# A change to a kernel

A Trainium2 kernel in raw Bass. Each change is traced through the code before it is run; then its result is given, and at the end why.

## The inputs

From the reference program:

~~~python
kernel_name = 'mk_cond_seq_d4_seqx_r4_3f8c28'
~~~

The reference program's inputs, by name, type and shape:

~~~text
x: float32 [64, 64, 256]
cond_1024: float32 [64, 256]
mask_BxS_bk1: bool [64, 64]
L0_cond_norm1_w: float32 [256]
L0_cond_film1_w: float32 [256, 512]
L0_cond_film1_b: float32 [512]
L0_cond_q_w: float32 [256, 256]
L0_cond_q_b: float32 [256]
L0_cond_k_w: float32 [256, 256]
L0_cond_k_b: float32 [256]
L0_cond_v_w: float32 [256, 256]
L0_cond_v_b: float32 [256]
L0_cond_proj_w: float32 [256, 256]
L0_cond_proj_b: float32 [256]
L0_cond_norm2_w: float32 [256]
L0_cond_film2_w: float32 [256, 512]
L0_cond_film2_b: float32 [512]
L0_cond_mlp_w1: float32 [256, 1024]
L0_cond_mlp_b1: float32 [1024]
L0_cond_mlp_w2: float32 [1024, 256]
L0_cond_mlp_b2: float32 [256]
L1_cond_g1: float32 [256]
L1_cond_g2: float32 [256]
L1_cond_w_qkv: float32 [256, 768]
L1_cond_b_qkv: float32 [768]
L1_cond_w_ao: float32 [256, 256]
L1_cond_b_ao: float32 [256]
L1_cond_w_fc: float32 [256, 2048]
L1_cond_b_fc: float32 [2048]
L1_cond_w_fo: float32 [1024, 256]
L1_cond_b_fo: float32 [256]
L1_cond_w_t1: float32 [256, 512]
L1_cond_b_t1: float32 [512]
L1_cond_w_t2: float32 [256, 1024]
L1_cond_b_t2: float32 [1024]
L2_cond_W_mod: float32 [256, 1536]
L2_cond_b_mod: float32 [1536]
L2_cond_W_qkv: float32 [256, 3072]
L2_cond_W_out: float32 [1024, 256]
L2_cond_b_out: float32 [256]
L2_cond_W1: float32 [256, 1024]
L2_cond_b1: float32 [1024]
L2_cond_W2: float32 [1024, 256]
L2_cond_b2: float32 [256]
L3_cond_qkv_w: float32 [768, 256]
L3_cond_qkv_b: float32 [768]
L3_cond_proj_w: float32 [256, 256]
L3_cond_proj_b: float32 [256]
L3_cond_fc1_w: float32 [1024, 256]
L3_cond_fc1_b: float32 [1024]
L3_cond_fc2_w: float32 [256, 1024]
L3_cond_fc2_b: float32 [256]
L3_cond_ada_w: float32 [1536, 256]
L3_cond_ada_b: float32 [1536]
~~~

## The kernel

This version passes the check below. Parts that the changes do not touch are left out, as marked.

~~~python
from contextlib import ExitStack
import numpy as np
import concourse.bass as bass
from concourse import mybir
ALU = mybir.AluOpType
ACT = mybir.ActivationFunctionType
AX = mybir.AxisListType
F32 = mybir.dt.float32
F32R = mybir.dt.float32r
U8 = mybir.dt.uint8
P = 128
S = 64
D = 256
DC = D // P
BLK = 512
SEQ = BLK // S
TILES = BLK // P
PAIRS = 8
HID = 8
HW = 17
MASKED = 4e9
CREDIT = 2
PHASES = [(kind, layer) for layer in range(4) for kind in ("attn", "mlp")]
UP = {("attn", 0): DC * 768, ("mlp", 0): DC * 1024, ("attn", 1): DC * 1280, ("mlp", 1): DC * 2048,
      ("attn", 2): DC * 3072, ("mlp", 2): DC * 1024, ("attn", 3): DC * 768, ("mlp", 3): DC * 1024}
DOWN = {(kind, layer): (8 if kind == "mlp" or layer == 2 else 2) * D for kind, layer in PHASES}
EPS = (1e-6, float(np.finfo(np.float32).eps), 1e-5, 1e-6)
SCORE_SCALE = (1 / 16, 1 / 4, 1 / 8, 1 / 4)
MOD = {("attn", 0): (0, 2, None), ("mlp", 0): (4, 6, None), ("attn", 1): (10, 8, None), ("mlp", 1): (14, 12, None),
       ("attn", 2): (18, 16, 20), ("mlp", 2): (24, 22, 26), ("attn", 3): (30, 28, 32), ("mlp", 3): (36, 34, 38)}
MODS = 40
MOD_COLS = {"film": DC * 1024, "t1": DC * 512, "mod2": DC * 1536, "mod3": DC * 1536, "t2": DC * 1024}
VEC = {}
# ... lines 34 to 40 left out
VECS = sum(n for _, n in VEC.values())
def order_of(kind, layer):
    prev = lambda s, k=0: (s, k, -1)
    own = lambda s, k=0: (s, k, 0)
    nxt = lambda s, k=0: (s, k, 1)
# ... lines 46 to 48 left out
                own("up", 6), own("down", 4), nxt("split"), own("up", 7), own("down", 5), own("down", 6),
                nxt("up", 0), own("down", 7), nxt("up", 1)]
    if layer == 0:
        return [own("scores"), nxt("stats"), own("v", 0), own("even_out"), nxt("norm"), own("v", 1), prev("proj"),
                nxt("turn"), own("probs_t"), nxt("split"), prev("back"), nxt("q", 0), own("pv"),
                own("share"), nxt("q", 1), nxt("k", 0), nxt("k", 1)]
    if layer in (1, 3):
        return [own("scores", 0), prev("probs_t", 7), own("q", 1), own("q_out", 1), prev("pv", 6), own("share"), own("scores", 1), own("probs_t", 0), own("v", 0), prev("pv", 7), own("v_out", 0), own("v", 1), own("v_out", 1), nxt("stats"), own("scores", 2), own("probs_t", 1), prev("merge"), own("k", 1), own("k_out", 1), own("pv", 0), nxt("norm"), own("scores", 3), own("probs_t", 2), prev("proj"), own("pv", 1), nxt("turn"), own("scores", 4), own("probs_t", 3), prev("back"), own("pv", 2), nxt("split"), own("scores", 5), own("probs_t", 4), own("pv", 3), nxt("k", 0), nxt("k_out", 0), own("scores", 6), own("probs_t", 5), own("pv", 4), nxt("q", 0), nxt("q_out", 0), own("scores", 7), own("probs_t", 6), own("pv", 5)]
    body = [prev("even_out", 7), own("scores", 0), own("q", 1), prev("pv", 6), own("k", 1), prev("pv2", 6),
            prev("probs_t", 7), own("v", 0), prev("proj", 5), prev("pv", 7), own("v", 1), prev("pv2", 7),
            own("even_out", 0), own("scores", 1), own("v", 2), own("v", 3), prev("proj", 6), own("probs_t", 0),
            own("q", 2), own("share"), own("k", 2), own("v", 4), prev("proj", 7), own("v", 5), own("v", 6),
            prev("back"), own("v", 7)]
    for p in range(2, PAIRS):
        body += [own("even_out", p - 1), own("scores", p)]
        if p < 7:
            body += [own("q", p + 1), own("pv", p - 2), own("k", p + 1), own("pv2", p - 2), own("probs_t", p - 1)]
        else:
            body += [own("pv", 5), nxt("q", 0), own("pv2", 5), nxt("k", 0), own("probs_t", 6)]
        body += {3: [nxt("stats")], 4: [nxt("norm")], 6: [nxt("turn"), nxt("split")]}.get(p, [])
        body += [own("proj", p - 3)] if p >= 3 else []
    return body
TABLE_AFTER = [("v", 0), ("v", 1), ("proj", 0), ("back", 0), ("pv", 0), ("share", 0)]
TABLE_BANKS = (3, 5)
W0_PARTS = 4
def fills_of(kind, layer):
    body = order_of(kind, layer)
    fills = [("turn", 0), ("turn", 1)]
    for off in (1, 0, -1):
        for s, k, o in body:
            if o == off and s in ("q", "k", "v"):
                fills += [(s, k)] * (2 if layer == 1 and s != "v" else 1)
    return fills
def counts_of(kind, layer):
    c = dict(stats_raw=1, stats=1, mean_sq=1 if layer < 2 else 0, rstd_in=1, rstd=1, normed=1, eps_added=1, modded=2,
             h_hi=2, h=2, out_rows=2, x_done=1)
    if kind == "mlp":
        n = HID * (2 if layer == 1 else 1)
        c.update({"a_full0": 1, "a_full1": 1, "a_free0": 1, "a_free1": 1,
                  "s_full0": n // 2, "s_full1": n // 2, "s_free0": n // 2, "s_free1": n // 2,
                  "hid32": HID, "hid_hi": HID, "hid": HID, "down": HID, "gate_in": HID if layer == 1 else 0,
                  "back": 1})
        return c
    fills = {0: 8, 1: 12, 2: 26, 3: 8}[layer] // 2
    c.update({"a_full0": fills, "a_full1": fills, "a_free0": fills, "a_free1": fills})
    n = 1 if layer == 0 else PAIRS
    c.update({"s_full0": n - n // 2, "s_full1": n // 2, "s_free0": n - n // 2, "s_free1": n // 2,
              "row_max": n, "shifted": n * (2 if layer == 0 else 1), "probs": n, "t_full": n, "probs_t": n})
    if layer in (0, 2):
        c.update(row_sum=n, row_inv=n, even=n)
    if layer == 0:
        c.update(q=2, k=2, v=2, w_full=3, w_free=1, att_hi=2, att=2)
    if layer in (1, 3):
        c.update(o_full=n, o_inv=n // 2, o_free=n // 2, q=2 * 2, k=4 * 2, v=2 * 2, q32=2, w_full=3, w_free=1, att_hi=2, att=2)
    if layer == 1:
        c.update(rot_a=4, rot_b=4, k32=2)
    if layer == 3:
        c.update(masked=n)
    if layer == 2:
        c.update(q=n, k=n, v=8, pv1=n, o_full=n, o_free=n, att_hi=n, att=n, proj=n, w_full=1)
    return c
NAMES = sorted({name for ph in PHASES for name in counts_of(*ph)})
def build(nc, x_in, cond_in, mask_k_in, mask_q_in, vec_in, modw_in, weights_in, out, phases=len(PHASES)):
    batch = cond_in.shape[2]
    blocks = batch // SEQ
    tiles = blocks * TILES
    before = {name: [0] for name in NAMES}
    for ph in range(len(PHASES)):
        for name in NAMES:
            before[name].append(before[name][-1] + blocks * counts_of(*PHASES[ph]).get(name, 0))
    def n_at(name, ph, b, k):
        return b * counts_of(*PHASES[ph]).get(name, 0) + (CREDIT + before[name][ph] + k)
    with ExitStack() as ctx:
        sem = {name: ctx.enter_context(nc.semaphore(name)) for name in NAMES}
        x_loaded = ctx.enter_context(nc.semaphore("x_loaded"))
        vec_loaded = ctx.enter_context(nc.semaphore("vec_loaded"))
        modw_loaded = {name: ctx.enter_context(nc.semaphore(f"modw_{name}_loaded")) for name in MOD_COLS}
        w0_staged = ctx.enter_context(nc.semaphore("w0_staged"))
        w0_hi_done = ctx.enter_context(nc.semaphore("w0_hi_done"))
        w0_ready = ctx.enter_context(nc.semaphore("w0_ready"))
        t1_ready = ctx.enter_context(nc.semaphore("t1_ready"))
        mask_loaded = ctx.enter_context(nc.semaphore("mask_loaded"))
        w_staged = ctx.enter_context(nc.semaphore("w_staged"))
        w_hi_done = ctx.enter_context(nc.semaphore("w_hi_done"))
        w_ready = ctx.enter_context(nc.semaphore("w_ready"))
        consts_ready = ctx.enter_context(nc.semaphore("consts_ready"))
        prepared = ctx.enter_context(nc.semaphore("prepared"))
        mask_made = ctx.enter_context(nc.semaphore("mask_made"))
        mod_mm = ctx.enter_context(nc.semaphore("mod_mm"))
        mod_act = ctx.enter_context(nc.semaphore("mod_act"))
        mod_dve = ctx.enter_context(nc.semaphore("mod_dve"))
        waits_passed = ctx.enter_context(nc.semaphore("waits_passed"))
        stored = ctx.enter_context(nc.semaphore("stored"))
        at = [nc.sbuf_base + (-nc.sbuf_base) % 32]
        def place(name, shape, dt, where=None):
            size = int(np.prod(shape[1:])) * (1 if dt == U8 else 4)
            size += -size % 32
            offset = at[0] if where is None else where
            if where is None:
                at[0] += size
            assert offset + size <= nc.sbuf_usable_end, (name, offset, size)
            return nc.alloc_sbuf_tensor_at(name, shape, dt, offset=offset)
        xres = place("xres", [P, tiles, D], F32)
# ... lines 152 to 154 left out
        hm = place("hm", [P, DC, BLK], F32)
        h_hi = place("h_hi", [P, DC, BLK], F32R)
        h_lo = place("h_lo", [P, DC, BLK], F32R)
# ... lines 158 to 166 left out
        sm = place("sm", [P, 2, SEQ], F32)
        ri = place("ri", [P, 2, SEQ], F32)
        mask_q8 = place("mask_q8", [P, batch], U8)
        work = at[0]
        pb = place("pb", [P, 2, BLK], F32)
        pt = place("pt", [P, 2, BLK], F32)
        at_hi = place("at_hi", [P, 2, BLK], F32R)
# ... lines 174 to 184 left out
        w_hi, w_lo = [], []
        for ph, (kind, layer) in enumerate(PHASES):
# ... lines 187 to 195 left out
        on = place("on", [P, SEQ, P], F32, free + 8192 + 16384 + 8704)
# ... lines 197 to 206 left out
        w0_staged_sb = place("w0_staged_sb", [P, UP["attn", 0] + DOWN["attn", 0]], F32, free)
# ... lines 208 to 211 left out
        psum = ctx.enter_context(nc.psum_tensor("psum", [P, 8, 512], F32))
        A_BANK, S_BANK, T_BANK, O_BANK, W_BANK = 0, 2, 4, 5, 6
        acc_a = [psum[:, A_BANK + i, :] for i in range(2)]
        scores = [psum[:, S_BANK + i, :] for i in range(2)]
# ... lines 216 to 219 left out
        def col(name, k=0, n=1):
            o = VEC[name][0] + k
            return vec[:, o:o + n]
        ident = col("ident", 0, P)
        def by_seq(ap):
            return ap.rearrange("p (b k) -> p b k", k=S)
        def over_tokens(per_seq):
            return per_seq.unsqueeze(2).to_broadcast([per_seq.shape[0], per_seq.shape[1], S])
        def modulation(slot, c, b):
            return over_tokens(mod[:, slot + c, bass.ds(b * SEQ, SEQ)])
        def run_phases(stage_of, engine, before_loop=None):
            orders = [order_of(*key) for key in PHASES[:phases]]
            def stages(ph, offset):
                return [(s, k) for s, k, off in orders[ph] if off == offset]
# ... lines 234 to 262 left out
        def shares_before(ph):
            return sum((UP[PHASES[q]] + DOWN[PHASES[q]]) // part_of(q, blocks) for q in range(1, ph))
        def pool_helps(ph):
            return PHASES[ph] in (("attn", 1), ("attn", 3))
        def is_first(b):
            return isinstance(b, int) and b == 0
        def a_slot(ph, s, k):
            return fills_of(*PHASES[ph]).index((s, k))
        def rotation(ph, s, k):
            fills = [f for f in fills_of(*PHASES[ph])[2::2] if f[0] in ("q", "k")]
            return fills.index((s, k)) + 1
        def wait_alone(eng, semaphore, value):
            eng.wait_ge(semaphore, value)
            eng.sem_inc(waits_passed, 1)
        def last_h_reader(ph, b):
            kind, layer = PHASES[ph - 1 if ph and is_first(b) else ph]
            name = "a_full1" if kind == "attn" else "s_full0" if layer == 1 else "s_full1"
            return sem[name], n_at(name, ph, b, 0)
        block = ctx.enter_context(nc.Block())
        @block.sync
        def _(sp):
# ... lines 284 to 287 left out
            for name, cols in MOD_COLS.items():
                modw_src[name] = modw_in[:, o:o + cols]
                o += cols
            sp.dma_start(cond[:, :, :], cond_in).then_inc(vec_loaded, 16)
            sp.dma_start(vec[:, :], vec_in).then_inc(vec_loaded, 16)
            sp.dma_start(modw["film"][:, :], modw_src["film"]).then_inc(modw_loaded["film"], 16)
            sp.dma_start(xres[:, 0:TILES, :], x_src[:, 0:TILES, :]).then_inc(x_loaded, 16)
            sp.dma_start(w0_staged_sb[:, :], weights_in[0]).then_inc(w0_staged, 16)
            sp.dma_start(xres[:, TILES:tiles, :], x_src[:, TILES:tiles, :]).then_inc(x_loaded, 16)
            if phases > 1:
                sp.dma_start(stage[:, 0:part_of(1, blocks)], weights_in[1][:, 0:part_of(1, blocks)]).then_inc(w_staged, 16)
            for name in ("t1", "mod2", "t2", "mod3"):
                sp.dma_start(modw[name][:, :], modw_src[name]).then_inc(modw_loaded[name], 16)
            sp.dma_start(mask_q8[:, :], mask_q_in).then_inc(mask_loaded, 16)
            for ph in range(1, phases):
                cols = (UP[PHASES[ph]] + DOWN[PHASES[ph]]) // blocks
                parts = -(-cols // 1024)
                part = cols // parts
                if ph == 6:
                    sp.wait_ge(sem["x_done"], n_at("x_done", 5, 0, 1))
                    sp.dma_start(mask_k8[:, :], mask_k_in.partition_broadcast(P)).then_inc(mask_loaded, 16)
                for i in range(blocks * parts):
                    n = shares_before(ph) + i
                    if n == 0:
                        continue
                    sp.wait_ge(w_ready, n)
                    sp.dma_start(stage[:, 0:part], weights_in[ph][:, i * part:(i + 1) * part]).then_inc(w_staged, 16)
            last = phases - 1
            with sp.Fori(0, blocks) as b:
                sp.wait_ge(sem["x_done"], n_at("x_done", last, b, 1 + 1))
# ... lines 318 to 321 left out
        def _(pe):
            def mod_product(name, rhs, bank, first, n_out):
                for m in range(n_out):
                    dst = psum[:, bank, m * batch:(m + 1) * batch]
                    for kc in range(DC):
                        w = kc * (MOD_COLS[name] // DC) + (first + m) * P
                        ins = nc.tensor.matmul(dst, modw[name][:, w:w + P], rhs[:, kc, :], start=kc == 0, stop=kc == DC - 1)
                ins.then_inc(mod_mm, 1)
# ... lines 330 to 332 left out
            def table_part(n):
                if n == 0:
                    pe.wait_ge(modw_loaded["t1"], 16)
                    mod_product("t1", cond, TABLE_BANKS[0], 0, 4)
                elif n == 1:
                    pe.wait_ge(mod_act, 1)
                    pe.wait_ge(modw_loaded["mod2"], 16)
                    mod_product("mod2", cond_silu, TABLE_BANKS[1], 0, 8)
                elif n == 2:
                    pe.wait_ge(t1_ready, 2)
                    pe.wait_ge(modw_loaded["t2"], 16)
                    mod_product("t2", t1_h, TABLE_BANKS[0], 0, 8)
                elif n == 3:
                    pe.wait_ge(mod_dve, 2)
                    mod_product("mod2", cond_silu, TABLE_BANKS[1], 8, 4)
                elif n == 4:
                    pe.wait_ge(mod_dve, 3)
                    pe.wait_ge(modw_loaded["mod3"], 16)
                    mod_product("mod3", cond_silu, TABLE_BANKS[0], 0, 8)
                else:
                    pe.wait_ge(mod_dve, 4)
                    mod_product("mod3", cond_silu, TABLE_BANKS[1], 8, 4)
            def weight(ph, part, kc, o, n=P):
                key = PHASES[ph]
                if part == "up":
                    c = kc * (UP[key] // DC) + o
                else:
                    c = UP[key] + kc * D + o
                return w_hi[ph][:, c:c + n], w_lo[ph][:, c:c + n]
            def project(dst, pairs, start=True, stop=True):
                for j, ((s_hi, s_lo), (m_hi, m_lo)) in enumerate(pairs):
                    nc.tensor.matmul(dst, s_lo, m_hi, start=start and j == 0, stop=False)
                    nc.tensor.matmul(dst, s_hi, m_lo, start=False, stop=False)
                    ins = nc.tensor.matmul(dst, s_hi, m_hi, start=False, stop=stop and j == len(pairs) - 1)
                return ins
            def fill_a(ph, b, n):
                pe.wait_ge(sem[f"a_free{n % 2}"], n_at(f"a_free{n % 2}", ph, b, n // 2))
                return acc_a[n % 2]
            def up_rows(ph, b, n, o):
                ins = project(fill_a(ph, b, n), [(weight(ph, "up", kc, o), (h_hi[:, kc, :], h_lo[:, kc, :]))
                                                 for kc in range(DC)])
                ins.then_inc(sem[f"a_full{n % 2}"], 1)
            def stage_of(ph, s, k, b):
# ... lines 376 to 387 left out
                    pe.wait_ge(sem["x_done"], n_at("x_done", ph, 0, 1))
# ... lines 389 to 445 left out
                                                   kx[:, c, 2 * j + g, :, :], start=True, stop=True)
                    ins.then_inc(sem[f"s_full{slot}"], 1)
                elif s == "probs_t":
                    ready = "even" if layer in (0, 2) else "probs"
                    pe.wait_ge(sem[ready], n_at(ready, ph, b, k + 1))
                    pe.wait_ge(sem["probs_t"], n_at("probs_t", ph, b, k))
                    for t in range(TILES):
                        ins = nc.tensor.transpose(probs_tp[:, t * P:(t + 1) * P], pb[:, slot, t * P:(t + 1) * P], ident)
                    ins.then_inc(sem["t_full"], 1)
                elif s == "pv" and layer == 0:
                    pe.wait_ge(sem["probs_t"], n_at("probs_t", ph, b, 1))
                    pe.wait_ge(sem["v"], n_at("v", ph, b, 2))
                    pe.wait_ge(sem["x_done"], n_at("x_done", ph, b, 1))
                    for m in range(DC):
                        for t in range(TILES):
# ... lines 461 to 463 left out
                elif s == "pv" and layer in (1, 3):
                    pe.wait_ge(sem["probs_t"], n_at("probs_t", ph, b, k + 1))
                    pe.wait_ge(sem["v"], n_at("v", ph, b, 4))
                    if slot == 0:
# ... lines 468 to 479 left out
                        pe.wait_ge(sem["probs_t"], n_at("probs_t", ph, b, k + 1))
# ... lines 481 to 495 left out
                    pe.wait_ge(sem["x_done"], n_at("x_done", ph, b, 1))
# ... lines 497 to 502 left out
                        pe.wait_ge(sem["x_done"], n_at("x_done", ph, b, 1))
# ... lines 504 to 506 left out
                    ins.then_inc(sem["proj"], 1)
# ... lines 508 to 536 left out
                        pe.wait_ge(sem["x_done"], n_at("x_done", ph, b, 1))
# ... lines 538 to 542 left out
                    ins.then_inc(sem["back" if kind == "mlp" else "w_full"], 1)
            pe.wait_ge(sem["x_done"], n_at("x_done", 0, 0, 1))
# ... lines 545 to 552 left out
            def table_part(n):
                if n == 0:
                    nc.scalar.activation(cond_silu[:, :, :], cond[:, :, :], ACT.Silu).then_inc(mod_act, 1)
                    act.wait_ge(mod_mm, 2)
                    for kc in range(DC):
                        nc.scalar.activation(t1_g[:, kc, :], psum[:, TABLE_BANKS[0], (2 + kc) * batch:(3 + kc) * batch],
                                             ACT.Silu, bias=col("t1_b", 2 + kc)).then_inc(mod_act, 1)
# ... lines 560 to 570 left out
                        nc.scalar.activation(h_hi[:, m, :], hm[:, m, :], ACT.Copy).then_inc(sem["h_hi"], 1)
# ... lines 572 to 641 left out
                                ins.then_inc(sem["probs"], 1)
# ... lines 643 to 645 left out
                                             scale=SCORE_SCALE[layer]).then_inc(sem["probs"], 1)
# ... lines 647 to 652 left out
                    nc.scalar.activation(pt[:, slot, :], probs_tp, ACT.Copy).then_inc(sem["probs_t"], 1)
# ... lines 654 to 665 left out
                    act.wait_ge(sem["proj"], n_at("proj", ph, b, k - 1))
# ... lines 667 to 691 left out
                    act.wait_ge(sem["back"], n_at("back", ph, b, 0))
# ... lines 693 to 697 left out
        def _(dve):
            dve.wait_ge(vec_loaded, 32)
            def mod_bias(slots, first, n):
                nc.vector.tensor_tensor(mod[:, first:first + n, :],
                                        slots.rearrange("p (n b) -> p n b", b=batch)[:, 0:n, :],
                                        col("mod_b", first, n).unsqueeze(2).to_broadcast([P, n, batch]),
                                        ALU.add).then_inc(mod_dve, 1)
            def mod_scale(slot, norm):
                for c in range(DC):
                    ap = mod[:, slot + c, :]
                    if norm is None:
                        nc.vector.tensor_scalar(ap, ap, 1.0, None, ALU.add).then_inc(consts_ready, 1)
                    else:
                        nc.vector.tensor_scalar(ap, ap, 1.0, col("norm", norm + c), ALU.add, ALU.mult).then_inc(consts_ready, 1)
            for layer in range(4):
                nc.vector.memset(eps_t[:, layer, :], EPS[layer]).then_inc(consts_ready, 1)
            nc.vector.memset(half_t[:, :], -0.5).then_inc(consts_ready, 1)
            nc.vector.memset(pb[:, :, :], 0.0).then_inc(consts_ready, 1)
            full = 8 * batch
            dve.wait_ge(mod_mm, 1)
            mod_bias(psum[:, 0, 0:full], 0, 8)
            dve.wait_ge(mod_dve, 1)
            for ph, norm in ((0, 0), (1, 2)):
                mod_scale(MOD[PHASES[ph]][0], norm)
            dve.wait_ge(consts_ready, 6 + 4)
            dve.sem_inc(sem["x_done"], 1)
            part = w0_staged_sb.shape[1] // W0_PARTS
            for n in range(W0_PARTS):
                where = slice(n * part, (n + 1) * part)
                dve.wait_ge(w0_hi_done, n + 1)
                nc.vector.tensor_tensor(w_lo[0][:, where], w0_staged_sb[:, where], w_hi[0][:, where].bitcast(F32),
                                        ALU.subtract).then_inc(w0_ready, 1)
            def table_part(n):
                first, second = (psum[:, bank, 0:full] for bank in TABLE_BANKS)
                if n == 0:
                    dve.wait_ge(mod_act, 3)
                    for kc in range(DC):
                        nc.vector.scalar_tensor_tensor(t1_h[:, kc, :], first[:, kc * batch:(kc + 1) * batch], col("t1_b", kc),
                                                       t1_g[:, kc, :], ALU.add, ALU.mult).then_inc(t1_ready, 1)
                    return
                dve.wait_ge(mod_mm, n + 2)
                if n == 1:
                    mod_bias(second, 16, 8)
                elif n == 2:
                    mod_bias(first, 8, 8)
                elif n == 3:
                    mod_bias(second, 24, 4)
                elif n == 4:
                    mod_bias(first, 28, 8)
                else:
                    mod_bias(second, 36, 4)
                    dve.wait_ge(mod_dve, 6)
                    for ph, norm in ((2, 4), (3, 6), (4, None), (5, None), (6, None), (7, None)):
                        mod_scale(MOD[PHASES[ph]][0], norm)
                    dve.wait_ge(consts_ready, 10 + 12)
            def stage_of(ph, s, k, b):
                kind, layer = PHASES[ph]
                c, j, slot = k // 4, k % 4, k % 2
                scale, shift, gate = MOD[PHASES[ph]]
                if s == "table":
                    table_part(k)
                if s == "share" and PHASES[ph] == ("mlp", 2) and isinstance(b, int) and b == blocks - 1:
                    dve.wait_ge(mask_loaded, 32)
                    nc.vector.tensor_tensor(by_seq(mask_bad[:, :]), over_tokens(mask_q8[:, :]), by_seq(mask_k8[:, :]),
                                            ALU.is_gt).then_inc(mask_made, 1)
                    dve.wait_ge(mask_made, 1)
                elif s == "stats":
                    if ph == 0 and isinstance(b, int):
                        dve.wait_ge(x_loaded, 16 * min(b + 1, 2))
                    if ph and isinstance(b, int) and b < 2:
                        dve.wait_ge(sem["x_done"], n_at("x_done", ph - 1, b + 1, 1))
                    for t in range(TILES):
                        ins = nc.vector.bn_stats(st[:, t, :], xres[:, b * TILES + t, :])
                    ins.then_inc(sem["stats_raw"], 1)
                    wait_alone(dve, sem["stats_raw"], n_at("stats_raw", ph, b, 1))
                    for t in range(TILES):
                        ins = nc.vector.bn_aggr(mv[:, t, :], st[:, t, :])
                    ins.then_inc(sem["stats"], 1)
                    dve.wait_ge(sem["stats"], n_at("stats", ph, b, 1))
                    if layer < 2:
                        nc.vector.tensor_tensor(ms[:, :], mv[:, :, 0], mv[:, :, 0], ALU.mult).then_inc(sem["mean_sq"], 1)
                        dve.wait_ge(sem["mean_sq"], n_at("mean_sq", ph, b, 1))
                        nc.vector.tensor_tensor(ms[:, :], ms[:, :], mv[:, :, 1], ALU.add).then_inc(sem["rstd_in"], 1)
# ... lines 781 to 791 left out
                elif s == "turn":
                    dve.wait_ge(sem["h"], n_at("h", ph, b, 0))
                    for m in range(DC):
                        n = n_at(f"a_full{m}", ph, b, 1)
                        dve.wait_ge(sem[f"a_full{m}"], n)
                        nc.vector.tensor_tensor(by_seq(hm[:, m, :]), by_seq(acc_a[m]), modulation(scale, m, b),
                                                ALU.mult).then_inc(sem[f"a_free{m}"], 1)
                    for m in range(DC if not pool_helps(ph) else 0):
                        dve.wait_ge(sem[f"a_free{m}"], n_at(f"a_free{m}", ph, b, 1))
                        nc.vector.tensor_tensor(by_seq(hm[:, m, :]), by_seq(hm[:, m, :]), modulation(shift, m, b),
                                                ALU.add).then_inc(sem["modded"], 1)
                elif s == "split" and not pool_helps(ph):
                    for m in range(DC):
                        dve.wait_ge(sem["h_hi"], n_at("h_hi", ph, b, m + 1))
                        nc.vector.tensor_tensor(h_lo[:, m, :], hm[:, m, :], h_hi[:, m, :].bitcast(F32),
                                                ALU.subtract).then_inc(sem["h"], 1)
                elif s in ("q", "k") and layer == 1:
                    n = a_slot(ph, s, k)
# ... lines 810 to 815 left out
                    for u, (bias, tab, cnt) in enumerate(((f"{s}1", "cos", "rot_a"), (f"{s}s1", "sin", "rot_b"))):
                        dve.wait_ge(sem[f"a_full{u}"], n_at(f"a_full{u}", ph, b, n // 2 + 1))
                        nc.vector.scalar_tensor_tensor(by_seq(rot[:, which, u, :]), by_seq(acc_a[u]), col(bias, k),
                                                       col(tab, 0, S).unsqueeze(1).to_broadcast([P, SEQ, S]),
                                                       ALU.add, ALU.mult).then_inc(sem[cnt], 1)
                        dve.wait_ge(sem[cnt], n_at(cnt, ph, b, nth))
                        dve.sem_inc(sem[f"a_free{u}"], 1)
# ... lines 823 to 843 left out
                elif s == "scores":
# ... lines 845 to 848 left out
                    if layer == 3:
                        nc.vector.scalar_tensor_tensor(pb[:, slot, :].rearrange("p (r w) -> p r w", w=P),
                                                       mask_bad[:, bass.ds(b * BLK + j * P, P)].unsqueeze(1).to_broadcast([P, 4, P]),
                                                       -MASKED, scores[slot].rearrange("p (r w) -> p r w", w=P),
                                                       ALU.mult, ALU.add).then_inc(sem["masked"], 1)
                        dve.wait_ge(sem["masked"], n_at("masked", ph, b, k + 1))
                        dve.sem_inc(sem[f"s_free{slot}"], 1)
                        sc = dst
                    nc.vector.tensor_reduce(mx[:, slot, :], sc, AX.X, ALU.max).then_inc(sem["row_max"], 1)
                    dve.wait_ge(sem["row_max"], n_at("row_max", ph, b, k + 1))
                    nc.vector.tensor_tensor(dst, sc, over_tokens(mx[:, slot, :]), ALU.subtract).then_inc(sem["shifted"], 1)
                    if layer != 3:
                        dve.wait_ge(sem["shifted"], n_at("shifted", ph, b, k + 1))
                        dve.sem_inc(sem[f"s_free{slot}"], 1)
                elif s == "even_out":
                    dve.wait_ge(sem["probs"], n_at("probs", ph, b, k + 1))
                    if layer == 0:
                        src, n = pb[:, 0, :].rearrange("p (t k) -> p t k", k=P), TILES
                    else:
                        src, n = by_seq(pb[:, slot, :]), SEQ
                    nc.vector.tensor_reduce(sm[:, slot, 0:n], src, AX.X, ALU.add).then_inc(sem["row_sum"], 1)
                    dve.wait_ge(sem["row_sum"], n_at("row_sum", ph, b, k + 1))
                    dve.wait_ge(sem["even"], n_at("even", ph, b, k - 1))
                    nc.vector.reciprocal(ri[:, slot, 0:n], sm[:, slot, 0:n]).then_inc(sem["row_inv"], 1)
                elif s == "pv" and layer in (1, 3):
                    if slot == 0:
# ... lines 875 to 877 left out
                    inv = ri[:, :, :].rearrange("p a (b r) -> p (a b) r", r=4)
                    nc.vector.reciprocal(inv, o4[:, :, :, HW - 1]).then_inc(sem["o_inv"], 1)
                    dve.wait_ge(sem["o_inv"], n_at("o_inv", ph, b, k // 2 + 1))
                    if k == 1:
                        dve.wait_ge(sem["w_full"], n_at("w_full", ph, b, -2))
                    u = (k // 2) % 2
                    nc.vector.tensor_tensor(on[:, 4 * u:4 * u + 4, c * S:(c + 1) * S].rearrange("p g (r w) -> p g r w", r=4),
                                            o4[:, :, :, 0:HW - 1], inv.unsqueeze(3).to_broadcast([P, 4, 4, 16]),
                                            ALU.mult).then_inc(sem["o_free"], 1)
                elif (s == "pv" and layer == 0) or s == "merge":
                    for m in range(DC):
# ... lines 889 to 919 left out
                        dve.wait_ge(sem["back"], n_at("back", ph, b, 0))
# ... lines 921 to 923 left out
                        dve.wait_ge(sem["proj"], n_at("proj", ph, b, PAIRS))
# ... lines 925 to 930 left out
                        dve.wait_ge(sem["back"], n_at("back", ph, b, 1))
# ... lines 932 to 937 left out
                    nc.vector.tensor_tensor(xs, xs, src, ALU.add).then_inc(sem["x_done"], 1)
            run_phases(stage_of, dve, lambda ph: dve.wait_ge(sem["x_done"], n_at("x_done", ph, 0, 1)))
        @block.gpsimd
        def _(pool):
# ... lines 942 to 957 left out
            def prepare_attention():
                nc.gpsimd.memset(kx[:, :, :, :, :], 0.0).then_inc(prepared, 1)
                nc.gpsimd.memset(vb[:, :, :, :], 0.0).then_inc(prepared, 1)
                prepares[0] += 2
                pool.wait_ge(prepared, prepares[0])
                for g in range(2):
                    rows = slice(g * S, (g + 1) * S)
                    nc.gpsimd.memset(vb[rows, :, g, :].rearrange("p t (r w) -> p t r w", w=HW)[:, :, :, HW - 1],
                                     1.0).then_inc(prepared, 1)
                    prepares[0] += 1
                    pool.wait_ge(prepared, prepares[0])
            prepares = [0]
            def stage_of(ph, s, k, b):
                kind, layer = PHASES[ph]
                slot = k % 2
                if s == "stats":
                    pool.wait_ge(sem["rstd_in"], n_at("rstd_in", ph, b, 1))
                    nc.gpsimd.tensor_tensor(ms[:, :], ms[:, :], eps_t[:, layer, :], ALU.add).then_inc(sem["eps_added"], 1)
                    pool.wait_ge(sem["eps_added"], n_at("eps_added", ph, b, 1))
                    nc.gpsimd.tensor_tensor(rstd[:, :], ms[:, :], half_t[:, :], ALU.pow).then_inc(sem["rstd"], 1)
                elif s == "turn" and pool_helps(ph):
                    for m in range(DC):
                        pool.wait_ge(sem[f"a_free{m}"], n_at(f"a_free{m}", ph, b, 1))
                        nc.gpsimd.tensor_tensor(by_seq(hm[:, m, :]), by_seq(hm[:, m, :]), modulation(MOD[PHASES[ph]][1], m, b),
                                                ALU.add).then_inc(sem["modded"], 1)
                elif s == "split" and pool_helps(ph):
                    for m in range(DC):
                        pool.wait_ge(sem["h_hi"], n_at("h_hi", ph, b, m + 1))
                        nc.gpsimd.tensor_tensor(h_lo[:, m, :], hm[:, m, :], h_hi[:, m, :].bitcast(F32),
                                                ALU.subtract).then_inc(sem["h"], 1)
                elif s in ("q", "k") and layer == 1:
                    pool.wait_ge(sem["rot_b"], n_at("rot_b", ph, b, rotation(ph, s, k)))
                    if s == "q":
                        nc.gpsimd.tensor_tensor(rot[:, 0, 0, :], rot[:, 0, 0, :], rot[:, 0, 1, :], ALU.add).then_inc(sem["q32"], 1)
                    else:
                        nc.gpsimd.tensor_tensor(rot[:, 1, 0, :], rot[:, 1, 0, :], rot[:, 1, 1, :], ALU.add).then_inc(sem["k32"], 1)
                elif s == "even_out":
                    pool.wait_ge(sem["row_inv"], n_at("row_inv", ph, b, k + 1))
                    if layer == 0:
                        ap = pb[:, 0, :].rearrange("p (t k) -> p t k", k=P)
                        inv = ri[:, 0, 0:TILES].unsqueeze(2).to_broadcast([P, TILES, P])
                    else:
                        ap, inv = by_seq(pb[:, slot, :]), over_tokens(ri[:, slot, :])
                    nc.gpsimd.tensor_tensor(ap, ap, inv, ALU.mult).then_inc(sem["even"], 1)
                elif s == "share":
                    if is_first(b):
                        pool.wait_ge(sem["x_done"], n_at("x_done", ph, 0, 1))
                        if PHASES[ph + 1:ph + 2] in ([("attn", 1)], [("attn", 3)]):
                            prepare_attention()
                    split_next(ph, b)
            run_phases(stage_of, pool)
def part_of(ph, blocks):
    cols = (UP[PHASES[ph]] + DOWN[PHASES[ph]]) // blocks
    return cols // -(-cols // 1024)
def rows_first(w):
    return w.reshape(-1, P, w.shape[1]).transpose(1, 0, 2)
# ... lines 1014 to 1020 left out
    def weights(up, down):
        return np.concatenate([rows_first(up).reshape(P, -1), rows_first(down).reshape(P, -1)], axis=1)
# ... lines 1023 to 1036 left out
    def cols(v):
        return v.reshape(-1, P).T
# ... lines 1039 to 1068 left out
def kernel(**inputs):
# ... lines 1070 to 1074 left out
    for name, a in arrays.items():
        sent[f"in_{name}_dram"] = a
        dram[name] = nc.dram_tensor(f"in_{name}_dram", a.shape, mybir.dt.from_np(a.dtype), kind="ExternalInput").ap()
    out = nc.dram_tensor("out_0_dram", (batch * S // P, P, D), F32, kind="ExternalOutput").ap()
# ... lines 1079 to 1082 left out
PHASE_LIMIT = len(PHASES)
~~~

## The check

Each version is built for the chip and then run in the instruction-level simulator with its race detector on. The run must end, and the outputs must be finite and agree with the reference within bounds. A version can fail by a data race, a semaphore race, a deadlock, NaN or inf, wrong values, a read of memory that it has not written, or a refusal by the build. The simulator fills memory that was never written with NaN and refuses most reads of bytes that still belong to an earlier tile. The race detector takes semaphore waits and drains, with what follows from them, as order. Queue order serves between TensorE's matmuls and transposes, except in the row-tile case below; on another engine it does not order a compute instruction's write after an earlier compute instruction's read, whatever the distance. It also counts as data races, when nothing orders them, two engines on one PSUM bank and 32-partition quadrant, reads included; two matmuls from different row tiles of one tiling mode into one bank and quadrant; and two Pool instructions in which different Q7 cores both read or both write the same 16 partitions, the cores being counted from each operand's start partition. A wait on an engine's compute instruction covers its earlier compute instructions. Most reads of SBUF or PSUM bytes last written under another tensor's name are refused, padding included.

## Change 1, to the kernel above

~~~diff
--- before.py
+++ after.py
@@ -49,26 +49,35 @@
                 own("up", 6), own("down", 4), nxt("split"), own("up", 7), own("down", 5), own("down", 6),
                 nxt("up", 0), own("down", 7), nxt("up", 1)]
     if layer == 0:
-        return [own("scores"), nxt("stats"), own("v", 0), own("even_out"), nxt("norm"), own("v", 1), prev("proj"),
-                nxt("turn"), own("probs_t"), nxt("split"), prev("back"), nxt("q", 0), own("pv"),
-                own("share"), nxt("q", 1), nxt("k", 0), nxt("k", 1)]
+        return [prev("probs_t"), nxt("stats"), own("scores"), prev("pv"), nxt("norm"), own("v", 0), own("v", 1),
+                nxt("turn"), nxt("split"), prev("proj"), nxt("q", 0), nxt("q", 1), prev("back"), nxt("k", 0),
+                nxt("k", 1), own("divide"), own("share")]
     if layer in (1, 3):
-        return [own("scores", 0), prev("probs_t", 7), own("q", 1), own("q_out", 1), prev("pv", 6), own("share"), own("scores", 1), own("probs_t", 0), own("v", 0), prev("pv", 7), own("v_out", 0), own("v", 1), own("v_out", 1), nxt("stats"), own("scores", 2), own("probs_t", 1), prev("merge"), own("k", 1), own("k_out", 1), own("pv", 0), nxt("norm"), own("scores", 3), own("probs_t", 2), prev("proj"), own("pv", 1), nxt("turn"), own("scores", 4), own("probs_t", 3), prev("back"), own("pv", 2), nxt("split"), own("scores", 5), own("probs_t", 4), own("pv", 3), nxt("k", 0), nxt("k_out", 0), own("scores", 6), own("probs_t", 5), own("pv", 4), nxt("q", 0), nxt("q_out", 0), own("scores", 7), own("probs_t", 6), own("pv", 5)]
-    body = [prev("even_out", 7), own("scores", 0), own("q", 1), prev("pv", 6), own("k", 1), prev("pv2", 6),
+        return [own("scores", 0), prev("probs_t", 7), own("q", 1), own("q_out", 1), prev("pv", 6), own("share"),
+                own("scores", 1), own("probs_t", 0), own("v", 0), prev("pv", 7), own("v_out", 0), own("v", 1),
+                own("v_out", 1), nxt("stats"),
+                own("scores", 2), own("probs_t", 1), prev("merge"), own("k", 1), own("k_out", 1), own("pv", 0), nxt("norm"),
+                own("scores", 3), own("probs_t", 2), prev("proj"), own("pv", 1), nxt("turn"),
+                own("scores", 4), own("probs_t", 3), prev("back"), nxt("split"), own("pv", 2),
+                own("scores", 5), own("probs_t", 4), own("pv", 3), nxt("k", 0), nxt("k_out", 0),
+                own("scores", 6), own("probs_t", 5), own("pv", 4), nxt("q", 0), nxt("q_out", 0),
+                own("scores", 7), own("pv", 5), own("probs_t", 6)]
+    body = [prev("divide", 7), own("scores", 0), own("q", 1), prev("pv", 6), own("k", 1), prev("pv2", 6),
             prev("probs_t", 7), own("v", 0), prev("proj", 5), prev("pv", 7), own("v", 1), prev("pv2", 7),
-            own("even_out", 0), own("scores", 1), own("v", 2), own("v", 3), prev("proj", 6), own("probs_t", 0),
+            own("divide", 0), own("scores", 1), own("v", 2), own("v", 3), prev("proj", 6), own("probs_t", 0),
             own("q", 2), own("share"), own("k", 2), own("v", 4), prev("proj", 7), own("v", 5), own("v", 6),
             prev("back"), own("v", 7)]
     for p in range(2, PAIRS):
-        body += [own("even_out", p - 1), own("scores", p)]
+        body += [own("divide", p - 1), own("scores", p)]
         if p < 7:
-            body += [own("q", p + 1), own("pv", p - 2), own("k", p + 1), own("pv2", p - 2), own("probs_t", p - 1)]
+            body += [own("q", p + 1), own("pv", p - 2), own("k", p + 1)] + ([nxt("turn")] if p == 6 else [])
+            body += [own("pv2", p - 2), own("probs_t", p - 1)]
         else:
             body += [own("pv", 5), nxt("q", 0), own("pv2", 5), nxt("k", 0), own("probs_t", 6)]
-        body += {3: [nxt("stats")], 4: [nxt("norm")], 6: [nxt("turn"), nxt("split")]}.get(p, [])
+        body += {3: [nxt("stats")], 4: [nxt("norm")], 6: [nxt("split")]}.get(p, [])
         body += [own("proj", p - 3)] if p >= 3 else []
     return body
-TABLE_AFTER = [("v", 0), ("v", 1), ("proj", 0), ("back", 0), ("pv", 0), ("share", 0)]
+TABLE_AFTER = [("pv", 0), ("v", 0), ("v", 1), ("proj", 0), ("back", 0), ("share", 0)]
 TABLE_BANKS = (3, 5)
 W0_PARTS = 4
 def fills_of(kind, layer):
@@ -95,7 +104,7 @@
     c.update({"s_full0": n - n // 2, "s_full1": n // 2, "s_free0": n - n // 2, "s_free1": n // 2,
               "row_max": n, "shifted": n * (2 if layer == 0 else 1), "probs": n, "t_full": n, "probs_t": n})
     if layer in (0, 2):
-        c.update(row_sum=n, row_inv=n, even=n)
+        c.update(row_sum=n, row_inv=n, divided=n)
     if layer == 0:
         c.update(q=2, k=2, v=2, w_full=3, w_free=1, att_hi=2, att=2)
     if layer in (1, 3):
@@ -120,7 +129,8 @@
         return b * counts_of(*PHASES[ph]).get(name, 0) + (CREDIT + before[name][ph] + k)
     with ExitStack() as ctx:
         sem = {name: ctx.enter_context(nc.semaphore(name)) for name in NAMES}
-        x_loaded = ctx.enter_context(nc.semaphore("x_loaded"))
+        x_first_loaded = ctx.enter_context(nc.semaphore("x_first_loaded"))
+        x_rest_loaded = ctx.enter_context(nc.semaphore("x_rest_loaded"))
         vec_loaded = ctx.enter_context(nc.semaphore("vec_loaded"))
         modw_loaded = {name: ctx.enter_context(nc.semaphore(f"modw_{name}_loaded")) for name in MOD_COLS}
         w0_staged = ctx.enter_context(nc.semaphore("w0_staged"))
@@ -167,7 +177,6 @@
         sm = place("sm", [P, 2, SEQ], F32)
         ri = place("ri", [P, 2, SEQ], F32)
         mask_q8 = place("mask_q8", [P, batch], U8)
-        work = at[0]
         pb = place("pb", [P, 2, BLK], F32)
         pt = place("pt", [P, 2, BLK], F32)
         at_hi = place("at_hi", [P, 2, BLK], F32R)
@@ -290,10 +299,10 @@
                 o += cols
             sp.dma_start(cond[:, :, :], cond_in).then_inc(vec_loaded, 16)
             sp.dma_start(vec[:, :], vec_in).then_inc(vec_loaded, 16)
+            sp.dma_start(xres[:, 0:TILES, :], x_src[:, 0:TILES, :]).then_inc(x_first_loaded, 16)
             sp.dma_start(modw["film"][:, :], modw_src["film"]).then_inc(modw_loaded["film"], 16)
-            sp.dma_start(xres[:, 0:TILES, :], x_src[:, 0:TILES, :]).then_inc(x_loaded, 16)
             sp.dma_start(w0_staged_sb[:, :], weights_in[0]).then_inc(w0_staged, 16)
-            sp.dma_start(xres[:, TILES:tiles, :], x_src[:, TILES:tiles, :]).then_inc(x_loaded, 16)
+            sp.dma_start(xres[:, TILES:tiles, :], x_src[:, TILES:tiles, :]).then_inc(x_rest_loaded, 16)
             if phases > 1:
                 sp.dma_start(stage[:, 0:part_of(1, blocks)], weights_in[1][:, 0:part_of(1, blocks)]).then_inc(w_staged, 16)
             for name in ("t1", "mod2", "t2", "mod3"):
@@ -446,7 +455,7 @@
                                                    kx[:, c, 2 * j + g, :, :], start=True, stop=True)
                     ins.then_inc(sem[f"s_full{slot}"], 1)
                 elif s == "probs_t":
-                    ready = "even" if layer in (0, 2) else "probs"
+                    ready = "divided" if layer in (0, 2) else "probs"
                     pe.wait_ge(sem[ready], n_at(ready, ph, b, k + 1))
                     pe.wait_ge(sem["probs_t"], n_at("probs_t", ph, b, k))
                     for t in range(TILES):
@@ -714,19 +723,22 @@
             nc.vector.memset(half_t[:, :], -0.5).then_inc(consts_ready, 1)
             nc.vector.memset(pb[:, :, :], 0.0).then_inc(consts_ready, 1)
             full = 8 * batch
-            dve.wait_ge(mod_mm, 1)
-            mod_bias(psum[:, 0, 0:full], 0, 8)
-            dve.wait_ge(mod_dve, 1)
-            for ph, norm in ((0, 0), (1, 2)):
-                mod_scale(MOD[PHASES[ph]][0], norm)
-            dve.wait_ge(consts_ready, 6 + 4)
-            dve.sem_inc(sem["x_done"], 1)
-            part = w0_staged_sb.shape[1] // W0_PARTS
-            for n in range(W0_PARTS):
-                where = slice(n * part, (n + 1) * part)
-                dve.wait_ge(w0_hi_done, n + 1)
-                nc.vector.tensor_tensor(w_lo[0][:, where], w0_staged_sb[:, where], w_hi[0][:, where].bitcast(F32),
-                                        ALU.subtract).then_inc(w0_ready, 1)
+            dve.wait_ge(consts_ready, 6)
+            def layer0_table():
+                dve.wait_ge(mod_mm, 1)
+                mod_bias(psum[:, 0, 0:full], 0, 8)
+                dve.wait_ge(mod_dve, 1)
+                for ph, norm in ((0, 0), (1, 2)):
+                    mod_scale(MOD[PHASES[ph]][0], norm)
+                dve.wait_ge(consts_ready, 6 + 4)
+                dve.sem_inc(sem["x_done"], 1)
+            def first_weights_lo():
+                part = w0_staged_sb.shape[1] // W0_PARTS
+                for n in range(W0_PARTS):
+                    where = slice(n * part, (n + 1) * part)
+                    dve.wait_ge(w0_hi_done, n + 1)
+                    nc.vector.tensor_tensor(w_lo[0][:, where], w0_staged_sb[:, where], w_hi[0][:, where].bitcast(F32),
+                                            ALU.subtract).then_inc(w0_ready, 1)
             def table_part(n):
                 first, second = (psum[:, bank, 0:full] for bank in TABLE_BANKS)
                 if n == 0:
@@ -756,6 +768,10 @@
                 scale, shift, gate = MOD[PHASES[ph]]
                 if s == "table":
                     table_part(k)
+                if ph == 0 and is_first(b) and s == "turn":
+                    layer0_table()
+                if ph == 0 and is_first(b) and s == "split":
+                    first_weights_lo()
                 if s == "share" and PHASES[ph] == ("mlp", 2) and isinstance(b, int) and b == blocks - 1:
                     dve.wait_ge(mask_loaded, 32)
                     nc.vector.tensor_tensor(by_seq(mask_bad[:, :]), over_tokens(mask_q8[:, :]), by_seq(mask_k8[:, :]),
@@ -763,7 +779,7 @@
                     dve.wait_ge(mask_made, 1)
                 elif s == "stats":
                     if ph == 0 and isinstance(b, int):
-                        dve.wait_ge(x_loaded, 16 * min(b + 1, 2))
+                        dve.wait_ge(x_first_loaded if b == 0 else x_rest_loaded, 16)
                     if ph and isinstance(b, int) and b < 2:
                         dve.wait_ge(sem["x_done"], n_at("x_done", ph - 1, b + 1, 1))
                     for t in range(TILES):
@@ -800,7 +816,7 @@
                         dve.wait_ge(sem[f"a_free{m}"], n_at(f"a_free{m}", ph, b, 1))
                         nc.vector.tensor_tensor(by_seq(hm[:, m, :]), by_seq(hm[:, m, :]), modulation(shift, m, b),
                                                 ALU.add).then_inc(sem["modded"], 1)
-                elif s == "split" and not pool_helps(ph):
+                elif s == "split":
                     for m in range(DC):
                         dve.wait_ge(sem["h_hi"], n_at("h_hi", ph, b, m + 1))
                         nc.vector.tensor_tensor(h_lo[:, m, :], hm[:, m, :], h_hi[:, m, :].bitcast(F32),
@@ -860,7 +876,7 @@
                     if layer != 3:
                         dve.wait_ge(sem["shifted"], n_at("shifted", ph, b, k + 1))
                         dve.sem_inc(sem[f"s_free{slot}"], 1)
-                elif s == "even_out":
+                elif s == "divide":
                     dve.wait_ge(sem["probs"], n_at("probs", ph, b, k + 1))
                     if layer == 0:
                         src, n = pb[:, 0, :].rearrange("p (t k) -> p t k", k=P), TILES
@@ -868,7 +884,7 @@
                         src, n = by_seq(pb[:, slot, :]), SEQ
                     nc.vector.tensor_reduce(sm[:, slot, 0:n], src, AX.X, ALU.add).then_inc(sem["row_sum"], 1)
                     dve.wait_ge(sem["row_sum"], n_at("row_sum", ph, b, k + 1))
-                    dve.wait_ge(sem["even"], n_at("even", ph, b, k - 1))
+                    dve.wait_ge(sem["divided"], n_at("divided", ph, b, k - 1))
                     nc.vector.reciprocal(ri[:, slot, 0:n], sm[:, slot, 0:n]).then_inc(sem["row_inv"], 1)
                 elif s == "pv" and layer in (1, 3):
                     if slot == 0:
@@ -980,25 +996,20 @@
                         pool.wait_ge(sem[f"a_free{m}"], n_at(f"a_free{m}", ph, b, 1))
                         nc.gpsimd.tensor_tensor(by_seq(hm[:, m, :]), by_seq(hm[:, m, :]), modulation(MOD[PHASES[ph]][1], m, b),
                                                 ALU.add).then_inc(sem["modded"], 1)
-                elif s == "split" and pool_helps(ph):
-                    for m in range(DC):
-                        pool.wait_ge(sem["h_hi"], n_at("h_hi", ph, b, m + 1))
-                        nc.gpsimd.tensor_tensor(h_lo[:, m, :], hm[:, m, :], h_hi[:, m, :].bitcast(F32),
-                                                ALU.subtract).then_inc(sem["h"], 1)
                 elif s in ("q", "k") and layer == 1:
                     pool.wait_ge(sem["rot_b"], n_at("rot_b", ph, b, rotation(ph, s, k)))
                     if s == "q":
                         nc.gpsimd.tensor_tensor(rot[:, 0, 0, :], rot[:, 0, 0, :], rot[:, 0, 1, :], ALU.add).then_inc(sem["q32"], 1)
                     else:
                         nc.gpsimd.tensor_tensor(rot[:, 1, 0, :], rot[:, 1, 0, :], rot[:, 1, 1, :], ALU.add).then_inc(sem["k32"], 1)
-                elif s == "even_out":
+                elif s == "divide":
                     pool.wait_ge(sem["row_inv"], n_at("row_inv", ph, b, k + 1))
                     if layer == 0:
                         ap = pb[:, 0, :].rearrange("p (t k) -> p t k", k=P)
                         inv = ri[:, 0, 0:TILES].unsqueeze(2).to_broadcast([P, TILES, P])
                     else:
                         ap, inv = by_seq(pb[:, slot, :]), over_tokens(ri[:, slot, :])
-                    nc.gpsimd.tensor_tensor(ap, ap, inv, ALU.mult).then_inc(sem["even"], 1)
+                    nc.gpsimd.tensor_tensor(ap, ap, inv, ALU.mult).then_inc(sem["divided"], 1)
                 elif s == "share":
                     if is_first(b):
                         pool.wait_ge(sem["x_done"], n_at("x_done", ph, 0, 1))
~~~

### Trace

1. Inventory, in diff order.
- `order_of`, layer 0: `probs_t` and `pv` move from own to prev, `divide` goes late, and `nxt` turn, split and q/k move up. Layers 1/3: `nxt("split")` goes before `pv` 2, and `pv` 5 before `probs_t` 6. Layer 2: `even_out` is renamed, and `nxt("turn")` goes before `pv2` 4 at p=6.
- `TABLE_AFTER` is rotated; banks 3 and 5 are unchanged.
- Semaphore `even` becomes `divided`. `x_loaded` is split into `x_first_loaded` and `x_rest_loaded`. `work` is removed. The first x load is issued before the film load.
- DVE: a wait of 6 on `consts_ready`; the film table and the first w_lo become functions called from block 0's turn and split.
- `split` is always on DVE; Pool's split is removed.

2. Layer 0 accumulator fills. `fills_of` gives turn 0,1; q0 2, q1 3, k0 4, k1 5; v0 6, v1 7. In iteration b the new list issues v0(b), v1(b), then turn(b+1), q0, q1, k0, k1. Issue order equals fill number, so each `a_free{n % 2}` wait refers to an earlier fill. This agrees with fills = 8, four per bank.

3. `pb` has one slot in layer 0. Can scores(b) overwrite it while PE still transposes block b-1? The DVE lines with its leading waits are left out. PE's list, however, is probs_t(b-1), then scores(b), whose last matmul does `ins.then_inc(sem[f"s_full{slot}"], 1)`. If DVE's read of the scores bank waits `s_full0`, as a correct bank handover needs, that covers the earlier transposes. Block b following block b-1's transpose is also the old relation, merely carried over an iteration edge.

4. `ri[:, 0]` is also one slot. `dve.wait_ge(sem["divided"], n_at("divided", ph, b, k - 1))` with k=0 covers only up to block b-2, so does block b's reciprocal race with Pool's divide(b-1)? PE's probs_t(b-1) waits `n_at(ready, ph, b, k + 1)` on `divided`, and PE's scores(b) follows that transpose. The chain Pool, PE, DVE scores(b), DVE divide(b) orders the write.

5. v and pt. pv(b-1) now precedes v0(b) in the same iteration, so v(b) does not reach the buffer before its reader. The v matmul is after pv on PE, and the evacuation follows `a_full`. For pt, the sequence is probs_t(b-1), pv(b-1), then probs_t(b) one iteration later, the same alternation as before. q/k: scores(b) precedes q0(b+1) on PE, and the copies out follow that fill.

6. W banks and the tail. pv(b) waits `n_at("x_done", ph, b, 1)` = 3+b, which counts credit 2, the table's increment, and blocks 0..b-1. back(b-1) is in iteration b and pv(b) in iteration b+1, so the wait refers backwards. For b=0 it is 3, for b=1 it is 4, and so on to the last block. Could a cycle arise in iteration b? PE's probs_t(b-1) needs divide(b-1), which all engines placed at the end of iteration b-1. Pool's list is stats(b+1), divide(b), share(b), all fed by earlier stages. No forward wait shows.

7. Table parts. In one iteration the new order meets prev pv, own v0, v1, prev proj, prev back, share, exactly the new list, so parts 0 to 5 still run in order. Part 0 moves earlier, but SP issues the t1 load with no wait on computation before it. DVE's part 0 reads bank 3 after `mod_act` 3; parts 1 to 5 wait `mod_mm` 3 to 7. Layer 0 has n=1 with `s_full1` zero, so bank 3 has no scores there.

8. Startup. DVE first makes the 6 constants (4 + 1 + 1) and waits 6; no later increment exists yet on that semaphore. Pool's stats reads `eps_t` and `half_t` after `rstd_in`, which DVE issues after that wait, so those writes are ordered. Then block 0's turn calls `layer0_table()`: `mod_mm` 1, bank 0, four scales, `consts_ready` 10, and the x_done increment. PE is waiting for x_done = 3 before its phases, having issued film. DVE gets there with no need of PE's turn: the printed inputs of its stats and rstd are xres, DVE and Pool. The norm lines are left out. Bank 0 is read before PE may write it.

9. Does the x_done delay trap another engine? Pool's first `share` waits 3, but its stats for block 0 comes earlier. DVE's own `before_loop` waits `n_at("x_done", 0, 0, 1)` = 3; the position in `run_phases` is left out, and it would hang only if called before the prologue's turn. Its name and the `is_first` guards for integer blocks place it at the loop, after the peeled blocks.

10. First weights. Block 0's split waits `w0_hi_done` 1 to 4, then writes `w_lo[0]` and gives `w0_ready`. If PE waited `w0_ready` ahead of turn there would be a cycle: turn, then DVE turn, then split. PE's place for that wait is not printed. Turn transposes normed rows and needs no weights; q is their first consumer and follows split in the list. Nothing printed makes the cycle.

11. `w0_staged_sb` lives longer now. It is 2048 columns, 8192 bytes at `free`. The overlays there are partly left out; `on` begins at free+33280, beyond it. A layer 0 buffer over these bytes before split is not shown.

12. x loads. b=0 waits the first semaphore for 16, integer b≥1 waits the rest for 16. Each has a single DMA, so the two loads can no longer fill one another's count. The Trainium skill warns of that for a shared DMA semaphore. Later blocks on DVE follow the b=1 wait.

13. Split on DVE in layers 1 and 3. Removed with Pool's block: the `h_hi` waits and the `h` increments. DVE has the same wait `n_at("h_hi", ph, b, m + 1)` and the same two increments, matching h=2. Pool's add into hm gives `modded`, ACT's copy gives `h_hi`, and DVE reads hm after that. Overwriting hm next time waits `h` in turn. h_lo's old readers on PE must be past before h_hi, for which `last_h_reader` exists; the place of its call is not printed, but other phases use DVE the same way after it. SBUF fp32 inputs and an F32R output are already used on DVE.

14. Layers 1/3 swap: pv 5 needs `probs_t` 5, issued in the scores 6 group, so it does not need probs_t 6. probs_t 6 uses pt slot 0, whose reader pv 4 is earlier. Layer 2: turn follows k 7, the final own fill, so bank numbering stays; norm was at p=4.

15. Phase edge: the last attn 0 block now leaves probs_t and pv to the next phase. Layers 1 to 3 already leave such prev stages to theirs, so the mechanism carries these names. Its body is left out, as are other uses of `work`, `even` and `x_loaded`, if any.

16. Weighing: no printed line gives a race, cycle or unwritten read. The riskiest new access is DVE's late use of bank 0 and x_done inside turn, closed by PE's wait `n_at("x_done", 0, 0, 1)` and DVE's `mod_mm` wait. A hang from an unseen startup wait is the main remaining risk. A pass is forecast.

Verdict before the run: it passes the check (chance of passing: 80 in 100).

### Result

The version passed the check.

## Why change 1 passed

A near version failed with a semaphore race:

~~~text
SemaphoreRace: DVE (I-9820) waits for semaphore $151 x_loaded >= 16, which can be met by SP (I-171) (incremented it to 16) and also by SP (I-174) (incremented it to 32): on hardware the wait may pass after either.
~~~

From that version to this one (the hunks that bear on the fault; 10 others are left out):

~~~diff
--- before.py
+++ after.py
@@ -122,5 +130,6 @@
     with ExitStack() as ctx:
         sem = {name: ctx.enter_context(nc.semaphore(name)) for name in NAMES}
-        x_loaded = ctx.enter_context(nc.semaphore("x_loaded"))
+        x_first_loaded = ctx.enter_context(nc.semaphore("x_first_loaded"))
+        x_rest_loaded = ctx.enter_context(nc.semaphore("x_rest_loaded"))
         vec_loaded = ctx.enter_context(nc.semaphore("vec_loaded"))
         modw_loaded = {name: ctx.enter_context(nc.semaphore(f"modw_{name}_loaded")) for name in MOD_COLS}
@@ -292,8 +300,8 @@
             sp.dma_start(cond[:, :, :], cond_in).then_inc(vec_loaded, 16)
             sp.dma_start(vec[:, :], vec_in).then_inc(vec_loaded, 16)
-            sp.dma_start(xres[:, 0:TILES, :], x_src[:, 0:TILES, :]).then_inc(x_loaded, 16)
+            sp.dma_start(xres[:, 0:TILES, :], x_src[:, 0:TILES, :]).then_inc(x_first_loaded, 16)
             sp.dma_start(modw["film"][:, :], modw_src["film"]).then_inc(modw_loaded["film"], 16)
             sp.dma_start(w0_staged_sb[:, :], weights_in[0]).then_inc(w0_staged, 16)
-            sp.dma_start(xres[:, TILES:tiles, :], x_src[:, TILES:tiles, :]).then_inc(x_loaded, 16)
+            sp.dma_start(xres[:, TILES:tiles, :], x_src[:, TILES:tiles, :]).then_inc(x_rest_loaded, 16)
             if phases > 1:
                 sp.dma_start(stage[:, 0:part_of(1, blocks)], weights_in[1][:, 0:part_of(1, blocks)]).then_inc(w_staged, 16)
@@ -772,5 +780,5 @@
                 elif s == "stats":
                     if ph == 0 and isinstance(b, int):
-                        dve.wait_ge(x_loaded, 16 * min(b + 1, 2))
+                        dve.wait_ge(x_first_loaded if b == 0 else x_rest_loaded, 16)
                     if ph and isinstance(b, int) and b < 2:
                         dve.wait_ge(sem["x_done"], n_at("x_done", ph - 1, b + 1, 1))
~~~

This change moves the film table and the first w_lo out of DVE's startup into block 0's turn and split, so the first `stats` now waits for x ahead of them. That early wait is the place that could most easily have broken.

The near version probably already had the early wait (the startup lines are not among its printed hunks), but both x loads incremented `x_loaded`. DVE I-9820 waited for 16, and the message says SP I-171 (to 16) or SP I-174 (to 32) could meet it. The message names the fault: the wait can be met by an increment that it did not count, and such an increment races when it is ordered neither after the wait nor after the increments that the wait counted.

The Trainium skill's DMA page gives the chip's reason. A DMA's engines finish independently, so two in-flight DMAs on one semaphore can mix their partial counts, and 16 need not mean that the first load has landed.

Here `x_first_loaded` and `x_rest_loaded` each have one DMA, and `dve.wait_ge(x_first_loaded if b == 0 else x_rest_loaded, 16)` names the right one.

The passing kernel before the change shared `x_loaded` too. There DVE first passed `dve.wait_ge(w0_hi_done, n + 1)`. That follows the staged weights, whose DMA was issued after the first x load on the same queue, which is likely why the shared wait passed there. ACT's lines between are left out.

The trace in hindsight. The forecast was right. Step 12 decided it: one DMA per semaphore, and the shared-count hazard named. It did not say why the old shared wait had passed. Steps 3, 9, 10, 11, 13 and 15 rested partly on left-out lines: DVE's leading scores waits, `before_loop`, PE's `w0_ready` wait, the overlays, the `last_h_reader` call and `run_phases`. The pass settles for the simulator that none of these brings a hang, race or stale read; it settles nothing about the chip.

To carry over. When a change moves a DMA wait ahead of startup waits that came before it, check whether another DMA increments the same semaphore; if so, and that increment is ordered neither after the wait nor after the increments that the wait counts, and no wait still ahead of it shows that the first load has landed, the lower count no longer identifies the first load: give each such in-flight load its own semaphore, wait for their total, or issue the later load behind a wait for the first.
